# A change to a kernel

A Trainium2 kernel in Tile for eight cores. Each change is traced through the code before it is run; then its result is given, and at the end why.

## The inputs

From the reference program:

~~~python
kernel_name = 'mk_seq_preln_d1_jaxref_r4_5cbb7b'
_drawn_inputs = setup_float32
def setup_float32(seed: int=0):
    np.random.seed(seed)
    _w = jnp.asarray
    def _L0_attn_setup():
        import jax, jax.numpy as jnp
        import numpy as np
        B, S, E = (2, 1024, 256)
        H = 16
        W = 64
        def _chunk3(x):
            prev = jnp.pad(x[:, :-1], ((0, 0), (1, 0), (0, 0), (0, 0), (0, 0)))
            nxt = jnp.pad(x[:, 1:], ((0, 0), (0, 1), (0, 0), (0, 0), (0, 0)))
            return jnp.stack([prev, x, nxt], axis=-1)
        key = jax.random.key(0)
        ks = jax.random.split(key, 4)
        hs = jax.random.normal(ks[0], (B, S, E), jnp.float32)
        def lin(k):
            kw, kb = jax.random.split(k)
            return (jax.random.normal(kw, (E, E), jnp.float32) * 0.02, jax.random.normal(kb, (E,), jnp.float32) * 0.02)
        Wq, bq = lin(ks[1])
        Wk, bk = lin(ks[2])
        Wv, bv = lin(ks[3])
        return {'hidden_states': hs, 'Wq': Wq, 'bq': bq, 'Wk': Wk, 'bk': bk, 'Wv': Wv, 'bv': bv}
    _L0_attn_in = _L0_attn_setup()
    def _L0_ffn_setup():
        import jax, jax.numpy as jnp
        import numpy as np
        D = 256
        H = 1024
        E = 8
        TOPK = 2
        CAP_F = 1.25
        key = jax.random.key(0)
        ks = jax.random.split(key, 6)
        sc = 0.02
        return {'x': jax.random.normal(ks[0], (4, 512, D), jnp.float32), 'Wg': jax.random.normal(ks[1], (D, E), jnp.float32) * sc, 'bg': jnp.zeros((E,), jnp.float32), 'W1': jax.random.normal(ks[2], (E, D, H), jnp.float32) * sc, 'W2': jax.random.normal(ks[3], (E, D, H), jnp.float32) * sc, 'W3': jax.random.normal(ks[4], (E, H, D), jnp.float32) * sc}
    _L0_ffn_in = _L0_ffn_setup()
    _d = {'L0_attn_hidden_states': _L0_attn_in['hidden_states'], 'L0_attn_Wq': _L0_attn_in['Wq'], 'L0_attn_bq': _L0_attn_in['bq'], 'L0_attn_Wk': _L0_attn_in['Wk'], 'L0_attn_bk': _L0_attn_in['bk'], 'L0_attn_Wv': _L0_attn_in['Wv'], 'L0_attn_bv': _L0_attn_in['bv'], 'L0_ffn_Wg': _L0_ffn_in['Wg'], 'L0_ffn_bg': _L0_ffn_in['bg'], 'L0_ffn_W1': _L0_ffn_in['W1'], 'L0_ffn_W2': _L0_ffn_in['W2'], 'L0_ffn_W3': _L0_ffn_in['W3']}
    _x0 = _d['L0_attn_hidden_states']
    _d['L0_attn_hidden_states'] = jax.random.normal(jax.random.fold_in(jax.random.key(0), 1), (32, 512, 256), dtype=_x0.dtype)
    del _x0
    return _d
def setup_float32(seed=0):
    import zlib
    import numpy as np
    out = dict(_drawn_inputs(seed))
    spreads = {'L0_ffn_bg': (0.0, 0.749)}
    factors = {'L0_attn_Wq': 8.0,
     'L0_attn_bq': 8.0,
     'L0_attn_Wk': 8.0,
     'L0_attn_bk': 200.0,
     'L0_attn_bv': 2.787,
     'L0_ffn_Wg': 3.457,
     'L0_ffn_W1': 3.033,
     'L0_ffn_W2': 3.0,
     'L0_ffn_W3': 2.999}
    for name, (base, spread) in spreads.items():
        noise = np.random.default_rng([zlib.crc32(name.encode()), seed]).standard_normal(out[name].shape)
        drawn = base * np.exp(spread * noise) if base else spread * noise
        out[name] = jnp.asarray(drawn.astype(out[name].dtype))
    for name, factor in factors.items():
        out[name] = (out[name] * factor).astype(out[name].dtype)
    return out
def setup_inputs():
    return {k: jnp.asarray(v).astype(jnp.bfloat16) for k, v in setup_float32(0).items()}
~~~

## The kernel

This version passes the check below. Parts that the changes do not touch are left out, as marked.

~~~python
from contextlib import ExitStack
from itertools import chain
import concourse.bass as bass
import concourse.tile as tile
from concourse import mybir
from concourse.libnrt import PhysicalAddress, logical_to_physical_core_id
from concourse.masks import make_identity
from concourse.replica_groups import get_dma_mask_from_physical
from concourse.kernels.custom_comms.mesh import (
    tile_mesh_alltoall_device,
)
BF = mybir.dt.bfloat16
F16 = mybir.dt.float16
F32 = mybir.dt.float32
I32 = mybir.dt.int32
U32 = mybir.dt.uint32
ALU = mybir.AluOpType
ACTF = mybir.ActivationFunctionType
AX = mybir.AxisListType
NSTEP = 4
NE = 8
CAP = 2560
EPS = 1e-5
T1 = 2
PHASES = ((0, 1), (1, T1))
NPASS = -(-(18 - 1 - T1) // T1)
HALF = 1024
VS = 4096
RW = 304
BIG = 65536.0
DEN_LO = 1e-20
DEN_HI = 1e30
GROUPS = [list(range(8))]
def input_shard_spec():
    return {}
def bc(ap, shape):
    return ap.to_broadcast(shape)
class K:
    def __init__(self, tc, ins, outs):
        self.tc = tc
        self.nc = tc.nc
        self.ins = ins
        self.out = outs[0]
    def consts(self, pool, psum):
        nc, ins = self.nc, self.ins
        self.ident = pool.tile([128, 128], F16, name="ident")
        make_identity(nc, self.ident[:])
        identb = pool.tile([128, 128], BF, name="identb")
        make_identity(nc, identb[:])
        ones = pool.tile([128, 128], F16, name="ones")
        nc.vector.memset(ones[:], 1.0)
        self.ones = ones
        self.c128 = pool.tile([128, 128], F16, name="c128")
        nc.vector.memset(self.c128[:], 1.0 / 128)
        def mask(name, pattern, base, cm, op):
            m = pool.tile([128, 128], F16, name=name)
            nc.gpsimd.affine_select(m[:], ones[:], pattern, op, 0.0, base=base, channel_multiplier=cm)
            return m
        self.tri_incl = mask("tri_incl", [[1, 128]], 0, -1, ALU.is_ge)
        tri_strict = mask("tri_strict", [[1, 128]], 0, -1, ALU.is_gt)
        lt16 = mask("lt16", [[16, 8], [0, 16]], -1, -1, ALU.is_ge)
        le16b = pool.tile([128, 128], F16, name="le16b")
        nc.gpsimd.affine_select(
            le16b[:], ones[:], [[16, 8], [0, 16]], ALU.is_ge, 0.0, base=15, channel_multiplier=-1
        )
        self.m_lt = lt16
        self.m_le = le16b
        self.m_eq = pool.tile([128, 128], F16, name="m_eq")
        nc.vector.tensor_copy(self.m_eq[:], tri_strict[:])
        self.m_all0 = pool.tile([128, 128], F16, name="m_all0")
        p0 = pool.tile([128, 1], F32, name="p0")
        self.p0 = p0
        pi = pool.tile([128, 1], I32, name="pi")
        nc.gpsimd.iota(pi[:], [[0, 1]], base=0, channel_multiplier=1)
        pb = pool.tile([128, 1], I32, name="pb")
        nc.vector.tensor_single_scalar(pb[:], pi[:], 15, ALU.bitwise_and)
        nc.vector.tensor_single_scalar(p0[:], pb[:], 0.0, ALU.is_equal)
        nc.vector.tensor_scalar(self.m_all0[:], ones[:], p0[:], None, ALU.mult)
        self.m_pre = pool.tile([128, 128], F16, name="m_pre")
        nc.vector.tensor_scalar(self.m_pre[:], lt16[:], p0[:], None, ALU.mult)
        po = pool.tile([128, 1], I32, name="po")
        nc.vector.tensor_single_scalar(po[:], pi[:], 16, ALU.bitwise_and)
        modd = pool.tile([128, 1], F32, name="modd")
        nc.vector.tensor_single_scalar(modd[:], po[:], 0.0, ALU.not_equal)
        meven = pool.tile([128, 1], F32, name="meven")
        nc.vector.tensor_single_scalar(meven[:], po[:], 0.0, ALU.is_equal)
        self.modd, self.meven = modd, meven
        self.iota8 = pool.tile([128, 8], U32, name="iota8")
        nc.gpsimd.iota(self.iota8[:], [[1, 8]], base=0, channel_multiplier=0)
        nc.vector.tensor_single_scalar(self.base_loc[:], self.iota8[:], float(VS), ALU.mult)
        self.floor1 = pool.tile([128, 8], F32, name="floor1")
        nc.vector.tensor_single_scalar(self.floor1[:], self.base_loc[:], 128.0, ALU.add)
        i128 = pool.tile([128, 128], I32, name="i128")
        nc.gpsimd.iota(i128[:], [[1, 128]], base=0, channel_multiplier=0)
        self.iota128 = pool.tile([128, 128], F16, name="iota128")
        nc.vector.tensor_copy(self.iota128[:], i128[:])
        ih = pool.tile([128, 8, 3], I32, name="ih")
        nc.gpsimd.iota(ih[:], [[VS // 128, 8], [1, 3]], base=0, channel_multiplier=0)
        self.hlist = pool.tile([128, 24], F16, name="hlist")
        nc.vector.tensor_copy(self.hlist[:], ih[:].rearrange("p a b -> p (a b)"))
        ni = pool.tile([128, 16], I32, name="ni")
        nc.gpsimd.iota(ni[:], [[512, 4], [16, 4]], base=0, channel_multiplier=1)
        p48 = pool.tile([128, 1], I32, name="p48")
        nc.vector.tensor_single_scalar(p48[:], pi[:], 4, ALU.arith_shift_right)
        p48f = pool.tile([128, 1], F32, name="p48f")
        nc.vector.tensor_single_scalar(p48f[:], p48[:], 48.0, ALU.mult)
        self.nidx = pool.tile([128, 16], F32, name="nidx")
        nc.vector.tensor_scalar(self.nidx[:], ni[:], p48f[:], None, ALU.add)
        self.trash = [pool.tile([128, 1], F32, name=f"trash{ph}") for ph in range(2)]
        for ph in range(2):
            nc.vector.tensor_single_scalar(self.trash[ph][:], pi[:], float(HALF * (ph + 1)), ALU.add)
        self.mhalf = pool.tile([128, 4], F32, name="mhalf")
        nc.gpsimd.memset(self.mhalf[:], -0.5)
        cnt = pool.tile([128, 2], I32, name="cnt")
        nc.gpsimd.iota(cnt[:, 0:1], [[0, 1]], base=0, channel_multiplier=1)
        nc.gpsimd.iota(cnt[:, 1:2], [[0, 1]], base=127, channel_multiplier=-1)
        cf = pool.tile([128, 2], F32, name="cf")
        nc.vector.tensor_copy(cf[:], cnt[:])
        ge1 = pool.tile([128, 2], F32, name="ge1")
        nc.vector.tensor_single_scalar(ge1[:], cf[:], 63.5, ALU.is_lt)
        z1 = pool.tile([128, 2], F32, name="z1")
        nc.vector.tensor_single_scalar(z1[:], cf[:], 0.5, ALU.is_gt)
        nc.vector.tensor_mul(ge1[:], ge1[:], z1[:])
        nc.vector.tensor_mul(cf[:], cf[:], ge1[:])
        self.npad = cf
        wT = []
        for i, nm in enumerate(["Wq", "Wk", "Wv"]):
            w = pool.tile([128, 2, 256], BF, name="wld", bufs=2)
            nc.scalar.dma_start(w[:], ins["L0_attn_" + nm][:, :].rearrange("(t p) d -> p t d", p=128))
            ps = psum.tile([128, 2, 256], BF, name="tp", tag="tp")
            for t in range(2):
                for k in range(2):
                    nc.tensor.transpose(
                        ps[:, k, t * 128:(t + 1) * 128], w[:, t, k * 128:(k + 1) * 128], identb[:]
                    )
            o = pool.tile([128, 2, 256], BF, name="wT" + nm)
            if i == 0:
                nc.vector.tensor_single_scalar(o[:], ps[:], 0.25, ALU.mult)
            else:
                nc.vector.tensor_copy(o[:], ps[:])
            wT.append(o)
        self.WqT, self.WkT, self.WvT = wT
        bq16 = pool.tile([128, 2], BF, name="bq16")
        nc.scalar.dma_start(
            bq16[:], ins["L0_attn_bq"][:].rearrange("(t p) -> p t", p=128), allow_slow_non_contiguous=True
        )
        self.bq = pool.tile([128, 2], F32, name="bq")
        nc.vector.tensor_single_scalar(self.bq[:], bq16[:], 0.25, ALU.mult)
        bk16 = pool.tile([128, 2], BF, name="bk16")
        nc.scalar.dma_start(
            bk16[:], ins["L0_attn_bk"][:].rearrange("(t p) -> p t", p=128), allow_slow_non_contiguous=True
        )
        bk32 = pool.tile([128, 2], F32, name="bk32")
        nc.vector.tensor_single_scalar(bk32[:], bk16[:], -1.0, ALU.mult)
        hm = pool.tile([128, 8], F32, name="hm")
        nc.gpsimd.memset(hm[:], 1.0)
        hm2 = pool.tile([128, 8], F32, name="hm2")
        nc.gpsimd.affine_select(hm2[:], hm[:], [[-16, 8]], ALU.is_ge, 0.0, base=0, channel_multiplier=1)
        hm3 = pool.tile([128, 8], F32, name="hm3")
        nc.gpsimd.affine_select(hm3[:], hm2[:], [[16, 8]], ALU.is_ge, 0.0, base=15, channel_multiplier=-1)
        self.BKn = pool.tile([128, 2, 8], F16, name="BKn")
        for g in range(2):
            nc.vector.tensor_scalar(self.BKn[:, g, :], hm3[:], bk32[:, g:g + 1], None, ALU.mult)
        self.bv = pool.tile([128, 256], BF, name="bv")
        nc.scalar.dma_start(self.bv[:], ins["L0_attn_bv"][:].unsqueeze(0).to_broadcast([128, 256]))
        self.bg = pool.tile([128, 8], BF, name="bg")
        nc.scalar.dma_start(self.bg[:], ins["L0_ffn_bg"][:].unsqueeze(0).to_broadcast([128, 8]))
        self.Wg = pool.tile([128, 2, 8], BF, name="Wg")
        nc.scalar.dma_start(self.Wg[:], ins["L0_ffn_Wg"][:, :].rearrange("(k p) e -> p k e", p=128))
    def load_weights(self, pool, es):
        nc, ins = self.nc, self.ins
        for e in es:
            w1 = pool.tile([128, 2, 1024], BF, name=f"W1_{e}", bufs=1)
            nc.sync.dma_start(w1[:], ins["L0_ffn_W1"][e].rearrange("(k p) h -> p k h", p=128))
            w2 = pool.tile([128, 2, 1024], BF, name=f"W2_{e}", bufs=1)
            nc.sync.dma_start(w2[:], ins["L0_ffn_W2"][e].rearrange("(k p) h -> p k h", p=128))
            w3 = pool.tile([128, 8, 256], BF, name=f"W3_{e}", bufs=1)
            nc.sync.dma_start(w3[:], ins["L0_ffn_W3"][e].rearrange("(k p) d -> p k d", p=128))
            self.W1.append(w1)
            self.W2.append(w2)
            self.W3.append(w3)
    def rstd(self, pool, mv, tag):
        nc = self.nc
        ve = pool.tile([128, 4], F32, name="ve", tag=tag + "ve")
        nc.vector.tensor_single_scalar(ve[:], mv[:, :, 1], EPS, ALU.add)
        r = pool.tile([128, 4], F32, name="rs", tag=tag + "rs")
        nc.gpsimd.tensor_tensor(r[:], ve[:], self.mhalf[:], ALU.pow)
        nb = pool.tile([128, 4], F32, name="nb", tag=tag + "nb")
        nc.gpsimd.tensor_tensor(nb[:], mv[:, :, 0], r[:], ALU.mult)
        nc.gpsimd.tensor_scalar(nb[:], nb[:], -1.0, None, ALU.mult)
        return ve, r, nb
    def load_x(self, j):
        nc = self.nc
        x = self.ins["L0_attn_hidden_states"]
        xt = self.apool.tile([128, 4, 256], BF, name=f"xt{j}", bufs=1)
        nc.sync.dma_start(
            xt[:], x[bass.ds(self.pid + 8 * j, 1), :, :].rearrange("b (t p) d -> p (b t) d", p=128)
        )
        self.xt.append(xt)
    def norm1(self, j):
        nc, pool = self.nc, self.apool
        xt = self.xt[j]
        st = pool.tile([128, 4, 6], F32, name="st")
        mv = pool.tile([128, 4, 2], F32, name="mv")
        for h in range(2):
            for t in (2 * h, 2 * h + 1):
                nc.vector.bn_stats(st[:, t, :], xt[:, t, :])
            for t in (2 * h, 2 * h + 1):
                nc.vector.bn_aggr(mv[:, t, :], st[:, t, :])
            if h == 0:
                yield
                yield
        _, rs, nb = self.rstd(pool, mv, "a")
        xh = pool.tile([128, 4, 256], F16, name=f"xh{j % 3}", bufs=1)
        self.xh.append(xh)
        for t in range(4):
            nc.gpsimd.tensor_scalar(
                xh[:, t, :], xt[:, t, :], rs[:, t:t + 1], nb[:, t:t + 1], ALU.mult, ALU.add
            )
        yield
        yield
    def front(self, j):
        nc, pool = self.nc, self.apool
        xt, xh = self.xt[j], self.xh[j]
        yield
        xT = pool.tile([128, 2, 576], F16, name="xT", bufs=1)
        tp = self.transposes(xh, self.pp, "pj")
        yield
        nc.vector.tensor_copy(xT[:, :, 0:512], tp[:])
        nc.vector.tensor_copy(xT[:, :, 512:576], xT[:, :, 0:64])
        yield
        QT = pool.tile([128, 2, 512], F16, name="QT")
        Kb = pool.tile([128, 2, 8, 2, 64], F16, name="Kb")
        pad = self.pad[j % 2]
        Vb = self.Vb[j % 2]
        self.fr.append((xt, QT, Kb, Vb, pad))
        for g in range(2):
            pss = []
            for W in (self.WqT, self.WkT):
                ps = self.pp.tile([128, 512], F32, name="pj", tag="pj")
                for k in range(2):
                    nc.tensor.matmul(
                        ps[:], W[:, k, g * 128:(g + 1) * 128], xT[:, k, 0:512], start=(k == 0), stop=(k == 1)
                    )
                pss.append(ps)
            yield
            Kr = pool.tile([128, 512], F16, name="Kr")
            nc.scalar.copy(Kr[:], pss[1][:])
            nc.vector.tensor_scalar(QT[:, g, :], pss[0][:], self.bq[:, g:g + 1], None, ALU.add)
            for par, m in ((0, self.meven), (1, self.modd)):
                nc.vector.tensor_scalar(
                    Kb[:, g, :, par, :], Kr[:].rearrange("p (c i) -> p c i", i=64), m[:], None, ALU.mult
                )
            yield
        for w2 in range(2):
            pss = []
            for w in (2 * w2, 2 * w2 + 1):
                sh = w // 2
                ps = self.pp.tile([128, 2, 256], F32, name="pj", tag="pj")
                for ci in range(2):
                    c = 4 * (w % 2) + 2 * ci + sh
                    for k in range(2):
                        nc.tensor.matmul(
                            ps[:, ci, :], xT[:, k, c * 64:c * 64 + 128], self.WvT[:, k, :],
                            start=(k == 0), stop=False,
                        )
                    nc.tensor.matmul(ps[:, ci, :], self.c128[:], self.bv[:], start=False, stop=True)
                pss.append(ps)
            yield
            for w, ps in zip((2 * w2, 2 * w2 + 1), pss):
                sh = w // 2
                for par in range(2):
                    lo = par * 64
                    c = 4 * (w % 2) + sh + par
                    src = ps[lo:lo + 64, :, :].rearrange("p c (r q d) -> p c r q d", q=2, d=16)[:, :, :, par, :]
                    copy = nc.scalar.copy
                    if c < 6:
                        copy(Vb[lo:lo + 64, c:c + 3:2, :, par * 17:par * 17 + 16], src)
                    else:
                        for ci in range(2):
                            copy(Vb[lo:lo + 64, (c + 2 * ci) % 8, :, par * 17:par * 17 + 16], src[:, ci])
            yield
        ps = self.pp.tile([128, 2, 16], F32, name="pj", tag="pj")
        for mi, m in ((0, 0), (1, 3)):
            for g in range(2):
                nc.tensor.matmul(
                    ps[:, mi, g * 8:(g + 1) * 8], QT[:, g, m * 128:(m + 1) * 128], self.BKn[:, g, :],
                    start=True, stop=True,
                )
        yield
        nc.scalar.activation(pad[:], ps[:], ACTF.Exp)
        yield
    def scores(self, j, g, k):
        nc = self.nc
        xt, QT, Kb, Vb, pad = self.fr[j]
        P = self.P[g]
        lo = 128 if k == 0 else 64
        hi = 384 if k == 3 else 448
        tiles = [self.psS.tile([128, 2, 512], F32, name=f"S{h}", tag=f"S{h}") for h in range(2)]
        for h in range(2):
            for ci in range(2):
                c = 2 * k + ci
                q0 = max(0, c - 1) * 64
                q1 = min(8, c + 2) * 64
                base = 64 if ci == 0 else 256
                if c == 0:
                    base = 128
                for r in (2 * h, 2 * h + 1):
                    nc.tensor.matmul(
                        tiles[h][:, r % 2, base:base + (q1 - q0)],
                        Kb[r * 32:(r + 1) * 32, g, c, :, :],
                        QT[r * 32:(r + 1) * 32, g, q0:q1],
                        start=True,
                        stop=True,
                    )
            nc.scalar.activation(P[:, 2 * h:2 * h + 2, k, lo:hi], tiles[h][:, :, lo:hi], ACTF.Exp)
    def pv(self, j, g, m):
        nc, pool = self.nc, self.apool
        xt, QT, Kb, Vb, pad = self.fr[j]
        P = self.P[g]
        if g == 0 and m == 0:
            self.at.append(pool.tile([128, 4, 256], F32, name="at"))
            self.dn.append(pool.tile([128, 64], F32, name="dn"))
        po = self.po.tile([128, 136], F32, name="po", tag="po")
        for r in range(4):
            srcs = [(P[:, r, m, 128:256], 2 * m), (P[:, r, m, 256:384], 2 * m + 1)]
            if m > 0:
                srcs.append((P[:, r, m - 1, 384:512], 2 * m - 1))
            if m < 3:
                srcs.append((P[:, r, m + 1, 0:128], 2 * m + 2))
            for i, (l, c) in enumerate(srcs):
                nc.tensor.matmul(
                    po[:, r * 34:(r + 1) * 34], l, Vb[:, c, g * 4 + r, :], start=(i == 0), stop=(i == len(srcs) - 1)
                )
        self.evac = (j, g, m, po)
    def finish_pv(self):
        if self.evac is None:
            return
        nc, pool = self.nc, self.apool
        j, g, m, po = self.evac
        self.evac = None
        at, dn, pad = self.at[j], self.dn[j], self.fr[j][4]
        pov = po[:].rearrange("p (h d) -> p h d", d=17)
        rec = dn[:, (m * 2 + g) * 8:(m * 2 + g + 1) * 8]
        if m in (0, 3):
            den = pool.tile([128, 8], F32, name="den")
            nc.vector.scalar_tensor_tensor(
                den[:], pad[:, m // 3, g * 8:(g + 1) * 8], self.npad[:, m // 3:m // 3 + 1], pov[:, :, 16],
                ALU.mult, ALU.add,
            )
            nc.vector.reciprocal(rec, den[:])
        else:
            nc.vector.reciprocal(rec, pov[:, :, 16])
        nc.vector.tensor_tensor(
            at[:, m, g * 128:(g + 1) * 128].rearrange("p (h d) -> p h d", d=16),
            pov[:, :, 0:16],
            rec.unsqueeze(2).to_broadcast([128, 8, 16]),
            ALU.mult,
        )
    def attention(self):
        nc, E = self.nc, mybir.EngineType
        with self.tc.manual_schedule(engines={E.PE, E.Activation, E.DVE, E.Pool}):
            self.evac = None
            for j in range(2):
                for _ in self.norm1(j):
                    pass
                if j == 0:
                    for _ in self.front(0):
                        pass
            self.load_weights(self.wts, range(NE - 1))
            nc.sync.dma_start(self.yy[0][HALF:HALF + 128, :], self.zt[:])
            for i in list(range(8)) + [16]:
                nc.sync.dma_start(self.yy[1][i * 128:(i + 1) * 128, :], self.zt[:])
            norms = chain(self.norm1(2), self.norm1(3))
            fronts, posts, i = [], [], 0
            def run(gens):
                return [p for p in gens if next(p, 0) is None]
            while i < 8 * NSTEP + 4:
                if i % 8 == 2 and i < 8 * NSTEP - 8:
                    fronts.append(self.front(i // 8 + 1))
                if i % 8 == 1 and 8 < i < 8 * NSTEP + 4:
                    posts.append(self.post(i // 8 - 1))
                self.finish_pv()
                posts, fronts = run(posts), run(fronts)
                if i < 8 * NSTEP:
                    j, r = divmod(i, 8)
                    self.scores(j, r // 4, r % 4)
                if 4 <= i < 8 * NSTEP + 4:
                    j, r = divmod(i - 4, 8)
                    self.pv(j, r // 4, r % 4)
                fronts = run(fronts)
                posts = run(posts)
                next(norms, None)
                i += 1
            self.finish_pv()
        self.posts = posts
    def drain(self):
        while self.posts:
            self.posts = [p for p in self.posts if next(p, 0) is None]
    def transposes(self, src, pool, tag):
        nc = self.nc
        ps = pool.tile([128, 2, 512], F16, name="tp", tag=tag)
        for t in range(4):
            for k in range(2):
                nc.tensor.transpose(
                    ps[:, k, t * 128:(t + 1) * 128], src[:, t, k * 128:(k + 1) * 128], self.ident[:]
                )
        return ps
    def post(self, j):
        nc, pool = self.nc, self.apool
        last = j == NSTEP - 1
        xt, x1, dn = self.xt[j], self.at[j], self.dn[j]
        st = pool.tile([128, 4, 6], F32, name="st2")
        mv = pool.tile([128, 4, 2], F32, name="mv2")
# ... lines 415 to 425 left out
        snd = pool.tile([128, 4, RW], F16, name="snd")
# ... lines 427 to 435 left out
        gd = pool.tile([128, 2, 64], F32, name="gd")
        bad = pool.tile([128, 1], F32, name="bad")
# ... lines 438 to 449 left out
        xT = pool.tile([128, 2, 512], F16, name="x2T", bufs=1)
# ... lines 451 to 461 left out
        pg = self.po.tile([128, 4, 8], F32, name="pg", tag="po")
# ... lines 463 to 468 left out
        lg = pool.tile([128, 4, 8], F32, name="lg")
        nc.vector.tensor_tensor(lg[:], pg[:], self.bg[:].unsqueeze(1).to_broadcast([128, 4, 8]), ALU.add)
        mx = pool.tile([128, 4, 8], F32, name="mx")
        mi = pool.tile([128, 4, 8], U32, name="mi")
# ... lines 473 to 476 left out
        dv = pool.tile([128, 4], F32, name="dv")
# ... lines 478 to 485 left out
        th = pool.tile([128, 4], F32, name="th")
# ... lines 487 to 490 left out
        pc = self.po.tile([128, 5, 9], F32, name="pc", tag="po")
# ... lines 492 to 508 left out
        rcv = self.apool.tile([128, 4, RW], F16, name="rcv")
# ... lines 510 to 517 left out
        S = [128, 4, 8]
        pr = self.po.tile([128, 7, 9], F32, name="pr", tag="po")
# ... lines 520 to 532 left out
        slot = pool.tile(S, F32, name="slot")
        gp = pool.tile([128, 8], F32, name="gp")
        seq = pool.tile(S, F32, name="seq")
# ... lines 536 to 542 left out
        prod = pool.tile([128, 2, 4, 8], F32, name="prod")
# ... lines 544 to 547 left out
        ia = pool.tile([128, 8], F32, name="ia")
        nc.vector.tensor_reduce(ia[:], prod[:].rearrange("p c t e -> p (c t) e"), AX.X, ALU.add)
        ii = pool.tile([128, 8], I32, name="ii")
        nc.vector.tensor_copy(ii[:], ia[:])
        hl = pool.tile([128, 2, 8], I32, name="hl")
# ... lines 553 to 563 left out
        pi = self.po.tile([128, 2, 24], F32, name="pi", tag="po")
# ... lines 565 to 575 left out
        ms = pool.tile([128, 4, 2], F32, name="ms")
        nc.vector.tensor_add(ms[:], rcv[:, :, 300:302], rcv[:, :, 302:304])
        res = pool.tile([128, 4, 256], BF, name="res", bufs=1)
# ... lines 579 to 584 left out
    def invert(self, pool, pi, hf, vals):
        nc = self.nc
        eq = pool.tile([128, 8, 24], F16, name="eq")
# ... lines 588 to 591 left out
        oh = pool.tile([128, 8, 2, 24], F16, name="oh", bufs=1)
# ... lines 593 to 596 left out
        for i in range(8):
            ol = pool.tile([128, 128], F16, name="ol", bufs=8)
# ... lines 599 to 601 left out
            nc.tensor.matmul(pi[:], ol[:], oh[:, i], start=(i == 0), stop=(i == 7))
    def nview(self, d, j, t):
        return d[j * 512:(j + 1) * 512, :].rearrange("(r t p) f -> t r p f", r=8, t=4)[t]
    def finish_route(self, ph):
        nc = self.nc
        i0, nt = PHASES[ph]
        n = NE * nt
        src = self.info[:].rearrange("p a (e i) -> p a e i", e=NE)[:, :, :, i0:i0 + nt]
        f = self.cst.tile([128, 2, NE, nt], F32, name=f"inf{ph}")
        nc.vector.tensor_copy(f[:], src)
        f2 = f[:].rearrange("p a e i -> p a (e i)")
        gidx = self.cst.tile([128, n], I32, name=f"gidx{ph}")
        didx = self.cst.tile([128, n], I32, name=f"didx{ph}")
        d = self.cst.tile([128, n], F32, name=f"d{ph}")
        z = self.cst.tile([128, n], F32, name=f"z{ph}")
        nc.vector.tensor_copy(gidx[:], f2[:, 0])
        nc.vector.tensor_single_scalar(z[:], f2[:, 1], 0.0, ALU.is_equal)
        nc.vector.tensor_scalar(d[:], f2[:, 0], -1.0, self.trash[ph][:], ALU.mult, ALU.add)
        nc.vector.tensor_mul(d[:], d[:], z[:])
        nc.vector.tensor_add(didx[:], d[:], f2[:, 0])
        self.idx[ph] = (gidx, didx, f2)
    def ffn(self, ph, e):
        nc, pool = self.nc, self.fpool
        i0, nt = PHASES[ph]
        N = nt * 128
        gidx, didx, inf = self.idx[ph]
        xr = pool.tile([128, nt, 256], F16, name="xr", tag=f"xr{ph}", bufs=3)
        for i in range(nt):
            nc.gpsimd.indirect_dma_start(
                xr[:, i, :],
                None,
                self.xin[ph][:, :],
                bass.IndirectOffsetOnAxis(ap=gidx[:, e * nt + i:e * nt + i + 1], axis=0),
            )
        ps = self.ptf.tile([128, 2, N], F16, name="ftp", tag="ftp")
        for i in range(nt):
            for k in range(2):
                nc.tensor.transpose(
                    ps[:, k, i * 128:(i + 1) * 128], xr[:, i, k * 128:(k + 1) * 128], self.ident[:]
                )
        XT = pool.tile([128, 2, N], F16, name="XT", tag=f"XT{ph}")
        nc.vector.tensor_copy(XT[:], ps[:])
        h = pool.tile([128, 8, N], BF, name="h", tag=f"h{ph}")
        U = 512 // N
        for u in range(8 // U):
            pa = self.pab.tile([128, U, N], F32, name="pa", tag="pa")
            pb = self.pab.tile([128, U, N], F32, name="pb", tag="pb")
            for p, W in ((pa, self.W1[e]), (pb, self.W2[e])):
                for v in range(U):
                    hh = u * U + v
                    for k in range(2):
                        nc.tensor.matmul(
                            p[:, v, :], W[:, k, hh * 128:(hh + 1) * 128], XT[:, k, :], start=(k == 0), stop=(k == 1)
                        )
            sl = pool.tile([128, U, N], F32, name="sl", tag="sl")
            nc.scalar.activation(sl[:], pa[:], ACTF.Silu)
            nc.vector.tensor_tensor(h[:, u * U:(u + 1) * U, :], sl[:], pb[:], ALU.mult)
        for i in range(nt):
            py = self.pyp.tile([128, 256], F32, name="py", tag="py")
            for hh in range(8):
                nc.tensor.matmul(
                    py[:], h[:, hh, i * 128:(i + 1) * 128], self.W3[e][:, hh, :], start=(hh == 0), stop=(hh == 7)
                )
            c = e * nt + i
            y = pool.tile([128, 256], BF, name="y", tag="y", bufs=4)
            nc.scalar.activation(y[:], py[:], ACTF.Copy, scale=inf[:, 1, c:c + 1])
            nc.gpsimd.indirect_dma_start(
                self.yy[ph][:, :],
                bass.IndirectOffsetOnAxis(ap=didx[:, c:c + 1], axis=0),
                y[:],
                None,
                compute_op=ALU.add,
            )
    def run(self):
        nc, tc = self.nc, self.tc
        self.pid = nc.sync.partition_id()
        with ExitStack() as outer:
            def sb(name, bufs=1, st=outer):
                return st.enter_context(tc.sbuf_pool(name=name, bufs=bufs))
            def pm(name, bufs=1, st=outer):
                return st.enter_context(tc.psum_pool(name=name, bufs=bufs))
            self.cst = cst = sb("cst")
            dram = outer.enter_context(tc.tile_pool(name="dram", bufs=1, space=bass.MemoryType.DRAM))
            self.xin = [dram.tile([HALF * (p + 1), 256], F16, name=f"xin{p}") for p in range(2)]
            self.yy = [dram.tile([HALF * (p + 1) + 128, 256], BF, name=f"yy{p}") for p in range(2)]
            self.hf = cst.tile([128, NSTEP, 2, 8], F32, name="hf")
            self.vals = cst.tile([128, NSTEP, 2, 4, 2], F16, name="vals")
            self.info = cst.tile([128, 2, 24], F32, name="info")
            self.idx = [None, None]
            self.base_loc = cst.tile([128, 8], F32, name="base_loc")
            self.base_glb = cst.tile([128, 9], F32, name="base_glb")
            nc.vector.memset(self.base_glb[:], 0.0)
            with tc.psum_pool(name="pt0", bufs=1) as pt0:
                self.consts(cst, pt0)
            self.zt = cst.tile([128, 256], BF, name="zt")
            nc.gpsimd.memset(self.zt[:], 0.0)
            with ExitStack() as mid:
                self.wts = sb("wts", 1, mid)
                self.W1, self.W2, self.W3 = [], [], []
                self.apool = sb("att", 2, mid)
                self.po = pm("po", 2, mid)
                with ExitStack() as inn:
                    ap1 = sb("att1", 1, inn)
                    self.psS, self.pp = pm("psS", 1, inn), pm("pp", 2, inn)
                    self.P = [ap1.tile([128, 4, 4, 512], BF, name=f"P{g}") for g in range(2)]
                    self.Vb = [ap1.tile([128, 8, 8, 34], F16, name=f"Vb{g}") for g in range(2)]
                    self.pad = [ap1.tile([128, 2, 16], F32, name=f"pad{g}") for g in range(2)]
                    for g in range(2):
                        nc.gpsimd.memset(self.P[g][:, :, :, 0:64], 0.0)
                        nc.gpsimd.memset(self.P[g][:, :, :, 448:512], 0.0)
                        nc.gpsimd.memset(self.Vb[g][:], 0.0)
                        nc.gpsimd.memset(self.Vb[g][0:64, :, :, 16:17], 1.0)
                        nc.gpsimd.memset(self.Vb[g][64:128, :, :, 33:34], 1.0)
                    self.xt, self.xh, self.fr, self.at, self.dn = [], [], [], [], []
                    for j in range(NSTEP):
                        self.load_x(j)
                    self.attention()
                with ExitStack() as inn:
                    self.fpool = sb("ffn", 2, inn)
                    self.pab, self.ptf, self.pyp = pm("pab", 2, inn), pm("ptf", 1, inn), pm("pyp", 1, inn)
                    self.load_weights(self.fpool, [NE - 1])
                    self.drain()
                    for e in range(NE):
                        self.ffn(0, e)
                    self.finish_route(1)
                    over = self.overflow()
                    for e in range(NE):
                        self.ffn(1, e)
                    n = nc.values_load(over[0:1, 0:1], min_val=0, max_val=NPASS)
                    with tc.If(n > 0):
                        with tc.For_i(0, n):
                            self.extra_pass()
            with tc.sbuf_pool(name="fin", bufs=1) as fp:
                fa = fp.tile([128, 8, 4096], BF, name="fa")
                self.gather0(fa)
                ov = self.out.rearrange("b (t r p) d -> r (b t) (p d)", r=8, p=16)
                with tc.If(self.pid == 0):
                    for r in range(8):
                        nc.sync.dma_start(ov[r], fa[:, r, :])
    def overflow(self):
        nc, pool = self.nc, self.fpool
        ti = pool.tile([128, 3, NSTEP, 8], I32, name="ti", bufs=1)
        nc.vector.tensor_copy(ti[:, 0], self.hf[:, :, 0, :])
        nc.vector.tensor_single_scalar(ti[:, 1], ti[:, 0], 31, ALU.bitwise_and)
        tf = pool.tile([128, 2, NSTEP * 8], F32, name="tf", bufs=1)
        nc.vector.tensor_copy(tf[:, 0], ti[:, 1].rearrange("p j i -> p (j i)"))
        nc.vector.tensor_scalar(
            tf[:, 1].rearrange("p (j i) -> p j i", j=NSTEP), self.hf[:, :, 0, :], 256.0, -64.0, ALU.is_ge, ALU.mult
        )
        nc.vector.tensor_add(tf[:, 0], tf[:, 0], tf[:, 1])
        hit = pool.tile([128, NPASS], F16, name="hit", bufs=1)
        junk = pool.tile([128, NSTEP * 8], F32, name="junk", bufs=1)
        for p in range(NPASS):
            nc.vector.tensor_single_scalar(junk[:], tf[:, 0], 1 + T1 + T1 * p - 0.5, ALU.is_ge)
            with nc.allow_low_precision("counts up to 32"):
                nc.vector.tensor_reduce(hit[:, p:p + 1], junk[:], AX.X, ALU.max)
        ps = self.pyp.tile([128, NPASS], F32, name="po_hit", tag="py")
        nc.tensor.matmul(ps[:], self.ones[:], hit[:], start=True, stop=True)
        need = pool.tile([128, NPASS + 1], F32, name="need", bufs=1)
        nc.vector.tensor_single_scalar(need[:, 0:NPASS], ps[:], 0.5, ALU.is_ge)
        nc.vector.tensor_reduce(need[:, NPASS:], need[:, 0:NPASS], AX.X, ALU.add)
        over = self.cst.tile([128, 1], I32, name="over")
        nc.vector.tensor_copy(over[:], need[:, NPASS:])
        return over
    def extra_pass(self):
        nc, pool = self.nc, self.fpool
        nc.vector.tensor_single_scalar(self.hlist[:], self.hlist[:], float(T1), ALU.add)
        pi = self.pyp.tile([128, 2, 24], F32, name="pi2", tag="py")
        for j in range(NSTEP):
            self.invert(pool, pi, self.hf[:, j], self.vals[:, j])
            if j == 0:
                nc.vector.tensor_copy(self.info[:], pi[:])
            else:
                nc.vector.tensor_tensor(self.info[:], pi[:], self.info[:], ALU.add)
        self.finish_route(1)
        for e in range(NE):
            self.ffn(1, e)
    def gather0(self, fa):
        tc = self.tc
        lo = [y[0:HALF, :].rearrange("(p i) f -> p (i f)", p=64) for y in self.yy]
        hi = self.yy[1][HALF:2 * HALF, :].rearrange("(p i) f -> p (i f)", p=64)
        with tc.collective(replica_groups=GROUPS, shared_outs=[fa[:]], sems=1) as cc:
            for arm in tc.SwitchCoreId([mybir.EngineType.Pool], n=256):
                me = arm.logical % 8
                phys = [logical_to_physical_core_id(arm.logical - me + r, arm.node_id_4) for r in range(8)]
                masks = [get_dma_mask_from_physical(p, phys[0]) for p in phys]
                to = PhysicalAddress.from_phys(phys[0])
                cc.remote_dma_fused([
                    bass.RemoteDMATransfer(
                        dma_engine_mask=masks[me], srcs=lo, alu_op=1,
                        dsts=[bass.Dst(fa[0:64, me, :], rid=to.rid, pnc=to.pnc, write_sem=cc.sems[0].sem)],
                    )
                ])
                cc.remote_dma_fused([
                    bass.RemoteDMATransfer(
                        dma_engine_mask=masks[me], srcs=[hi], alu_op=0,
                        dsts=[bass.Dst(fa[64:128, me, :], rid=to.rid, pnc=to.pnc, write_sem=cc.sems[0].sem)],
                    )
                ])
                if me == 0:
                    cc.wait_inc(cc.sems[0], 2 * sum(m.bit_count() for m in masks), acquire=[fa[:]])
def kernel(tc, ins, outs):
    K(tc, ins, outs).run()
~~~

## The check

Each version is built for the chip and then run in the instruction-level simulator with its race detector on. The run must end, and the outputs must be finite and agree with the reference within bounds. A version can fail by a data race, a semaphore race, a deadlock, NaN or inf, wrong values, a read of memory that it has not written, or a refusal by the build. The simulator fills memory that was never written with NaN and refuses most reads of bytes that still belong to an earlier tile. Tile gives a tile its slot at its first write; tiles of one tag take their slots in the order in which the code first writes them, while other ready work may be reordered; a deadlock over slots is found when the kernel is built.

## Change 1, to the kernel above

~~~diff
--- before.py
+++ after.py
@@ -30,6 +30,7 @@
 BIG = 65536.0
 DEN_LO = 1e-20
 DEN_HI = 1e30
+REDO = 32
 GROUPS = [list(range(8))]
 def input_shard_spec():
     return {}
@@ -45,7 +46,7 @@
         nc, ins = self.nc, self.ins
         self.ident = pool.tile([128, 128], F16, name="ident")
         make_identity(nc, self.ident[:])
-        identb = pool.tile([128, 128], BF, name="identb")
+        self.identb = identb = pool.tile([128, 128], BF, name="identb")
         make_identity(nc, identb[:])
         ones = pool.tile([128, 128], F16, name="ones")
         nc.vector.memset(ones[:], 1.0)
@@ -97,7 +98,9 @@
         ih = pool.tile([128, 8, 3], I32, name="ih")
         nc.gpsimd.iota(ih[:], [[VS // 128, 8], [1, 3]], base=0, channel_multiplier=0)
         self.hlist = pool.tile([128, 24], F16, name="hlist")
-        nc.vector.tensor_copy(self.hlist[:], ih[:].rearrange("p a b -> p (a b)"))
+        self.hlist0 = pool.tile([128, 24], F16, name="hlist0")
+        nc.gpsimd.tensor_copy(self.hlist0[:], ih[:].rearrange("p a b -> p (a b)"))
+        nc.gpsimd.tensor_copy(self.hlist[:], self.hlist0[:])
         ni = pool.tile([128, 16], I32, name="ni")
         nc.gpsimd.iota(ni[:], [[512, 4], [16, 4]], base=0, channel_multiplier=1)
         p48 = pool.tile([128, 1], I32, name="p48")
@@ -123,6 +126,7 @@
         nc.vector.tensor_mul(ge1[:], ge1[:], z1[:])
         nc.vector.tensor_mul(cf[:], cf[:], ge1[:])
         self.npad = cf
+        self.haspad = ge1
         wT = []
         for i, nm in enumerate(["Wq", "Wk", "Wv"]):
             w = pool.tile([128, 2, 256], BF, name="wld", bufs=2)
@@ -219,7 +223,7 @@
             )
         yield
         yield
-    def front(self, j):
+    def front(self, j, safe=False):
         nc, pool = self.nc, self.apool
         xt, xh = self.xt[j], self.xh[j]
         yield
@@ -288,7 +292,10 @@
                     start=True, stop=True,
                 )
         yield
-        nc.scalar.activation(pad[:], ps[:], ACTF.Exp)
+        if safe:
+            nc.vector.tensor_copy(pad[:], ps[:])
+        else:
+            nc.scalar.activation(pad[:], ps[:], ACTF.Exp)
         yield
     def scores(self, j, g, k):
         nc = self.nc
@@ -717,20 +724,20 @@
                         self.load_x(j)
                     self.attention()
                 with ExitStack() as inn:
-                    self.fpool = sb("ffn", 2, inn)
-                    self.pab, self.ptf, self.pyp = pm("pab", 2, inn), pm("ptf", 1, inn), pm("pyp", 1, inn)
-                    self.load_weights(self.fpool, [NE - 1])
+                    self.ffn_pools(sb, pm, inn)
                     self.drain()
                     for e in range(NE):
                         self.ffn(0, e)
                     self.finish_route(1)
-                    over = self.overflow()
+                    code = self.overflow()
                     for e in range(NE):
                         self.ffn(1, e)
-                    n = nc.values_load(over[0:1, 0:1], min_val=0, max_val=NPASS)
+                    n = nc.values_load(code[0:1, 0:1], min_val=0, max_val=NPASS + REDO)
                     with tc.If(n > 0):
-                        with tc.For_i(0, n):
+                        with tc.For_i(0, n & (REDO - 1)):
                             self.extra_pass()
+                with tc.If(n >= REDO):
+                    self.redo(sb, pm)
             with tc.sbuf_pool(name="fin", bufs=1) as fp:
                 fa = fp.tile([128, 8, 4096], BF, name="fa")
                 self.gather0(fa)
@@ -738,6 +745,120 @@
                 with tc.If(self.pid == 0):
                     for r in range(8):
                         nc.sync.dma_start(ov[r], fa[:, r, :])
+    def ffn_pools(self, sb, pm, st):
+        self.fpool = sb("ffn", 2, st)
+        self.pab, self.ptf, self.pyp = pm("pab", 2, st), pm("ptf", 1, st), pm("pyp", 1, st)
+        for w in (self.W1, self.W2, self.W3):
+            del w[NE - 1:]
+        self.load_weights(self.fpool, [NE - 1])
+    def redo(self, sb, pm):
+        nc, tc = self.nc, self.tc
+        nc.vector.tensor_single_scalar(self.base_loc[:], self.iota8[:], float(VS), ALU.mult)
+        nc.vector.memset(self.base_glb[:], 0.0)
+        nc.vector.tensor_copy(self.hlist[:], self.hlist0[:])
+        for i in range(8):
+            nc.sync.dma_start(self.yy[1][i * 128:(i + 1) * 128, :], self.zt[:])
+        self.xh, self.fr, self.at, self.dn = [], [], [], []
+        with ExitStack() as inn:
+            ap1 = sb("att2", 1, inn)
+            self.spool = sb("safe", 2, inn)
+            self.pp, self.psr = pm("pp", 2, inn), pm("psr", 2, inn)
+            self.Vb = [ap1.tile([128, 8, 8, 34], F16, name=f"Vb{g}") for g in range(2)]
+            self.pad = [ap1.tile([128, 2, 16], F32, name=f"pad{g}") for g in range(2)]
+            self.Ps = [ap1.tile([128, 4, 128], BF, name=f"Ps{g}") for g in range(2)]
+            self.nopad = ap1.tile([128, 2], F32, name="nopad")
+            nc.vector.tensor_scalar(self.nopad[:], self.haspad[:], -1.0, 3e38, ALU.add, ALU.mult)
+            for g in range(2):
+                nc.gpsimd.memset(self.Ps[g][:, 0, 64:128], 0.0)
+                nc.gpsimd.memset(self.Ps[g][:, 3, 0:64], 0.0)
+                nc.gpsimd.memset(self.Vb[g][:], 0.0)
+                nc.gpsimd.memset(self.Vb[g][0:64, :, :, 16:17], 1.0)
+                nc.gpsimd.memset(self.Vb[g][64:128, :, :, 33:34], 1.0)
+            for j in range(NSTEP):
+                for gen in (self.norm1(j), self.front(j, True)):
+                    for _ in gen:
+                        pass
+                self.safe_attention(j)
+                for _ in self.post(j):
+                    pass
+        with ExitStack() as inn:
+            self.ffn_pools(sb, pm, inn)
+            for e in range(NE):
+                self.ffn(0, e)
+            self.finish_route(1)
+            code = self.overflow()
+            for e in range(NE):
+                self.ffn(1, e)
+            n = nc.values_load(code[0:1, 0:1], min_val=0, max_val=NPASS + REDO)
+            with tc.For_i(0, n & (REDO - 1)):
+                self.extra_pass()
+    def safe_attention(self, j):
+        nc, pool = self.nc, self.spool
+        xt, QT, Kb, Vb, pad = self.fr[j]
+        mx = pool.tile([128, 4, 16], F32, name="smx")
+        for m in range(4):
+            c0, c1 = max(0, 2 * m - 1), min(8, 2 * m + 3)
+            for g in range(2):
+                for r in range(4):
+                    rows, h = slice(r * 32, (r + 1) * 32), g * 8 + 2 * r
+                    ps = self.psr.tile([128, c1 - c0, 2, 64], F32, name="sr", tag="sr")
+                    nc.tensor.matmul(
+                        ps[:].rearrange("p c q i -> p (c q i)"), QT[rows, g, m * 128:(m + 1) * 128],
+                        Kb[rows, g, c0:c1, :, :].rearrange("p c q i -> p (c q i)"), start=True, stop=True,
+                    )
+                    for half in range(2):
+                        hs = slice(half * 64, half * 64 + 64)
+                        a0 = max(0, 2 * m - 1 + half) - c0
+                        a1 = min(8, 2 * m + 2 + half) - c0
+                        nc.vector.tensor_reduce(
+                            mx[hs, m, h:h + 2], ps[hs, a0:a1].rearrange("p c q i -> p q c i"), AX.XY, ALU.max
+                        )
+        for i in range(2):
+            pm = pool.tile([128, 16], F32, name="spm")
+            nc.vector.tensor_scalar(pm[:], pad[:, i], self.nopad[:, i:i + 1], None, ALU.add)
+            nc.vector.tensor_max(mx[:, 3 * i], mx[:, 3 * i], pm[:])
+        nm = pool.tile([128, 2, 4, 16], BF, name="snm")
+        nc.vector.tensor_single_scalar(nm[:, 0], mx[:], -1.0, ALU.mult)
+        res = pool.tile([128, 4, 16], F32, name="sres")
+        nc.vector.scalar_tensor_tensor(res[:], mx[:], -1.0, nm[:, 0], ALU.mult, ALU.subtract)
+        nc.vector.tensor_copy(nm[:, 1], res[:])
+        nc.vector.tensor_add(mx[:], nm[:, 0], nm[:, 1])
+        for i in range(2):
+            nc.vector.tensor_add(pad[:, i], pad[:, i], mx[:, 3 * i])
+            nc.vector.tensor_scalar(pad[:, i], pad[:, i], self.haspad[:, i:i + 1], None, ALU.mult)
+        nc.scalar.activation(pad[:], pad[:], ACTF.Exp)
+        self.at.append(self.apool.tile([128, 4, 256], F32, name="at"))
+        self.dn.append(self.apool.tile([128, 64], F32, name="dn"))
+        for m in range(4):
+            for g in range(2):
+                po = self.po.tile([128, 136], F32, name="po", tag="po")
+                for r in range(4):
+                    rows, h = slice(r * 32, (r + 1) * 32), g * 8 + 2 * r
+                    L = pool.tile([128, 2, 2, 64], BF, name="sL")
+                    nc.vector.tensor_copy(L[:], nm[:, :, m, h:h + 2].unsqueeze(3).to_broadcast([128, 2, 2, 64]))
+                    P = self.Ps[r % 2]
+                    ps = self.psr.tile([128, 4, 128], F32, name="sk", tag="sk")
+                    cs = [(i, 2 * m - 1 + i) for i in range(4) if 0 <= 2 * m - 1 + i < 8]
+                    for i, c in cs:
+                        nc.tensor.matmul(
+                            ps[:, i, :], Kb[rows, g, c, :, :], QT[rows, g, m * 128:(m + 1) * 128],
+                            start=True, stop=False,
+                        )
+                        for a in range(2):
+                            nc.tensor.matmul(
+                                ps[:, i, :], L[:, a].rearrange("p q i -> p (q i)"), self.identb[:],
+                                start=False, stop=(a == 1),
+                            )
+                    for i, c in cs:
+                        lo, hi = (0, 64, 128)[i == 3:][0], 64 if i == 0 else 128
+                        nc.scalar.activation(P[:, i, lo:hi], ps[:, i, lo:hi], ACTF.Exp)
+                    for i, c in cs:
+                        nc.tensor.matmul(
+                            po[:, r * 34:(r + 1) * 34], P[:, i, :], Vb[:, c, g * 4 + r, :],
+                            start=(i == cs[0][0]), stop=(i == cs[-1][0]),
+                        )
+                self.evac = (j, g, m, po)
+                self.finish_pv()
     def overflow(self):
         nc, pool = self.nc, self.fpool
         ti = pool.tile([128, 3, NSTEP, 8], I32, name="ti", bufs=1)
@@ -760,8 +881,10 @@
         need = pool.tile([128, NPASS + 1], F32, name="need", bufs=1)
         nc.vector.tensor_single_scalar(need[:, 0:NPASS], ps[:], 0.5, ALU.is_ge)
         nc.vector.tensor_reduce(need[:, NPASS:], need[:, 0:NPASS], AX.X, ALU.add)
+        bad = pool.tile([128, 1], F32, name="badg", bufs=1)
+        nc.vector.tensor_scalar(bad[:], self.base_glb[:, 8:9], 0.5, float(REDO), ALU.is_ge, ALU.mult)
         over = self.cst.tile([128, 1], I32, name="over")
-        nc.vector.tensor_copy(over[:], need[:, NPASS:])
+        nc.vector.tensor_add(over[:], need[:, NPASS:], bad[:])
         return over
     def extra_pass(self):
         nc, pool = self.nc, self.fpool
~~~

### Trace

1. The hunks in order.
   - `REDO = 32` is new.
   - `identb` is kept as `self.identb`.
   - `hlist0` is a new F16 tile of 48 bytes. `hlist` is now copied from it, both on GpSimd.
   - `self.haspad = ge1` is a new name.
   - `front` gets `safe`, which copies `pad` raw instead of taking Exp.
   - `run` uses `ffn_pools`, widens the loaded value to 0..NPASS+32, loops `n & 31` times, and adds `If(n >= REDO): self.redo`.
   - `ffn_pools`, `redo` and `safe_attention` are new, with pools att2, safe, pp, psr.
   - `overflow` adds 32 when `base_glb[:, 8:9]` is at least 0.5.

2. `hlist`: `iota` writes `ih`, then `nc.gpsimd.tensor_copy(self.hlist0[:], ih...)`, then the copy into `hlist`. The Trainium skill's GPSIMD page warns that one Pool instruction does not fence the next across cores. Each core reads only its own 16 partitions here, and Tile adds the semaphores. Values reach 7·32+2 = 226, exact in F16. Closed.

3. `haspad`: `ge1` is (cf < 63.5)·(cf > 0.5), written before `self.haspad = ge1` and not written afterwards. It sits in `cst`. `npad` is cf·ge1, so haspad is 1 exactly where npad is nonzero.

4. `overflow`: `base_glb` is [128, 9], and column 8 exists. `nc.vector.memset(self.base_glb[:], 0.0)` writes it first. `bad` is 0 or 32, `need[:, NPASS:]` is at most NPASS. NPASS is -(-(18-1-2)//2) = 8, so `over` is at most 40 and the bound NPASS+REDO = 40 holds. `n & 31` gives 0..8 back. The lines that raise column 8 are in `post`, partly left out.

5. Does the check's data set column 8? `front` leaves bk out of `Kr`, so real scores carry only q·(Wk x), and the pad score is -q·bk. With Wq at 0.16 over 256 normalised inputs, q has spread about 2.6, and k likewise. A real score has spread about 2.6·2.6·4/4, near 7. A pad score has spread near 10, as bk has spread 4. Reaching DEN_HI = 1e30 needs an exponent near 69, several spreads away. The redo branch therefore probably stays untaken, but it must still be built, and should be right if taken.

6. Main path with n in 0..8: `If(n > 0)` and `For_i(0, n & 31)` run the same trips as before. With n = 32 the loop has zero trips. `n` comes from `values_load` before the If, so later reuse of the `over` slot in `redo` does not alter it.

7. `ffn_pools`: at the first call W1 has 7 entries, so `del w[7:]` removes nothing and expert 7 is appended. In `redo` the list has 8; the stale entry from the closed pool goes and index 7 is new. Without the `del`, `self.W1[7]` would name a closed pool's tile. Closed.

8. PSUM in `redo`: `po` holds 2 banks, `pp` 2, `psr` has tags sr and sk with 2 each, making 4. Total 8 of 8. sr at its widest is 4·2·64·4 = 2048 bytes, one bank; sk is 4·128·4 = 2048. Afterwards ffn: pab 4, ptf 1, pyp 1, po 2, again 8. The earlier inn stack has closed, since the new If stands outside it and inside `mid`.

9. SBUF in `redo`: att1 held 2·16 KiB of P plus Vb and pad. Now att2 holds the same Vb and pad plus 2·1 KiB of Ps, and safe about 3 KiB. The peak is smaller; the other growth is tens of bytes.

10. `safe_attention` maxima. m = 0: c0 = 0, c1 = 3, so 384 columns are written. Half 0 reads 0:2, half 1 reads 0:3. m = 1: c0 = 1, c1 = 5; half 0 reads 0:3, half 1 reads 1:4. m = 3: c0 = 5, c1 = 8; half 0 reads 0:3, half 1 reads 1:3. All reads are within written columns, and each half gets its own three blocks. All of `mx` is written: 4 m, 8 pairs of heads, both halves.

11. Second scores. Are accumulation groups in one bank safe? For each i, the K matmul has `start=True`, and two identity matmuls follow with `start=False` before the next i starts. The PSUM page says start clears bits over the bank, not data, so finished groups keep their values. `L.T @ ident` gives row (q i), column query = nm of that query and head, the wanted shift. Row tile r and the full-height matmul share row groups; different r take successive sk tiles, with two live tiles in different banks. Closed.

12. Zero blocks. i = 0 gives lo 0, hi 64; i = 3 gives `(0, 64, 128)[True:][0]` = 64, hi 128; others 0..128. The memsets fill 64:128 of slot 0 and 0:64 of slot 3. For m = 0, cs is i = 1..3; for m = 3, i = 0..2. PV reads only i in cs. Nothing unwritten is read.

13. Pads: `nopad` is 0 or -3e38, finite in F32. The shift uses `nm[:,0] + nm[:,1]`, the same two bf16 values as step 11, so numerator and pad agree. Rows without pads become exp(0) = 1 times npad 0.

14. State: `fr`, `xh`, `at`, `dn` are emptied and refilled per j, so `self.at[j]` in `post` is the new tile. `xt{j}` has bufs=1 and is never reallocated. `base_loc`, `base_glb`, `hlist` and yy[1]'s first 1024 rows are reset. yy[0]'s residual write and `finish_route(0)` are presumably in the left-out lines of `post`.

15. Does `post` inside an If hold a collective? The import of `tile_mesh_alltoall_device` and the `rcv` tile suggest an exchange in left-out lines. Column 8 of `base_glb` seems meant to be a global count, so that cores would agree on the branch, but its writers are not shown. Whether the builder takes such a collective under an If cannot be seen; this remains the largest open point.

16. Slot order in `redo`: norm1, front, safe attention, post run in sequence per j. `po` tiles are evacuated by `finish_pv` before the next is written. sL with 2 buffers is consumed by the same r. No cycle appears.

17. No printed line shows a fault. The riskiest new access is the shared-bank accumulation in sk, closed by the group order in step 11. The remaining doubt is a build refusal or a hang around the exchange in the conditional branch. The forecast is a pass.

Verdict before the run: it passes the check (chance of passing: 66 in 100).

### Result

The version passed the check.

## Why change 1 passed

A near version deadlocked:

~~~text
concourse.bass_interp.DeadlockException: Deadlock detected!
Core 0, ins I-4785, BassTilePoolBoundary (release boundary of pool ffn) from kernel.py::726 deadlocked waiting for instruction I-11620, InstMatmult from kernel.py::669 to complete in instruction I-4785
Core 0, ins I-4785, BassTilePoolBoundary (release boundary of pool ffn) from kernel.py::726 deadlocked waiting for instruction I-9858, InstMatmult from kernel.py::660 to complete in instruction I-4785
Core 0, ins I-4785, BassTilePoolBoundary (release boundary of pool ffn) from kernel.py::726 deadlocked waiting for instruction I-10689, InstMatmult from kernel.py::669 to complete in instruction I-4785
[cut]
~~~

From that version to this one:

~~~diff
--- before.py
+++ after.py
@@ -749,4 +749,6 @@
         self.fpool = sb("ffn", 2, st)
         self.pab, self.ptf, self.pyp = pm("pab", 2, st), pm("ptf", 1, st), pm("pyp", 1, st)
+        for w in (self.W1, self.W2, self.W3):
+            del w[NE - 1:]
         self.load_weights(self.fpool, [NE - 1])
     def redo(self, sb, pm):
~~~

The easiest place to break is the second weight load. `self.W1`, `self.W2` and `self.W3` are Python lists that `load_weights` only appends to. After the main path each holds eight tiles: seven from `wts`, and index 7 from the first `ffn` pool.

`redo` runs after that pool's stack has closed and calls `ffn_pools` again. The new expert-7 tiles come from a second `ffn` pool. Without the `del`, the append would put them at index 8, while `ffn(ph, 7)` reads `self.W1[e]`, `self.W2[e]` and `self.W3[e]` at index 7, the old pool's tiles.

The rule comes from the message: the release boundary of a pool waits for every instruction that uses its tiles. In the near version, `BassTilePoolBoundary (release boundary of pool ffn)` waits for `InstMatmult` instructions. Counted from the diff's hunk headers, line 726 is the main path's second `with ExitStack() as inn:`, and lines 660 and 669 are the two weight matmuls of `ffn`. Their instruction numbers are above the boundary's, and after that stack only `redo` calls `ffn`. The message does not name the tiles, but index 7 of W1, W2 and W3 is the only tile of the closed pool that these matmuls can reach, and the differing lines remove it.

`del w[NE - 1:]` cuts each list to seven, so index 7 is the tile just loaded from the open pool, and no later matmul touches the closed one. On the first call it removes nothing. `wts` lives in `mid`, still open around `redo`, so experts 0 to 6 stay valid.

On a chip. No chip run of this version is shown, and a pass in the simulator leaves that open.

The trace in hindsight. The forecast was right. Step 7 decided it: it found the stale index 7 and the `del` that cures it, though the last step called the sk accumulation the riskiest access.

Step 10 is loose at the edges: "each half gets its own three blocks" does not hold for half 0 of m = 0 or half 1 of m = 3, which get two, as its own ranges show. Step 9's "safe about 3 KiB" is rounded up. The tags smx, spm, snm, sres and sL take 256 + 64 + 256 + 256 + 512 = 1344 bytes, 2688 for two buffers, so about 2.6 KiB; the conclusion stands.

Steps 14 and 15 rested on left-out lines of `post`, step 5 on an estimate of spreads. The result settles that the build accepts `post` under the If and that no slot cycle exists. Whether the redo branch was taken, and whether its values are right, is not shown.

To carry over. When a change calls a pool-opening helper a second time, check that Python lists holding tiles from the first, closed pool are cut back, so no later instruction indexes a tile whose pool release must wait for it.
